# A change to a kernel

A Trainium2 kernel in raw Bass. Each change is traced through the code before it is run; then its result is given, and at the end why.

## The inputs

From the reference program:

~~~python
kernel_name = 'mk_adj_ffn_d1_adj_r2_1264e5'
_drawn_inputs = setup_inputs
def setup_inputs(seed: int=0):
    np.random.seed(seed)
    _w = jnp.asarray
    def _rec_inputs():
        import jax
        import jax.numpy as jnp
        _gk = jax.random.key(seed)
        x = -0.0002928 + 1 * jax.random.normal(jax.random.fold_in(_gk, 1), (4096, 256), jnp.float32)
        _w = (1.0 + jnp.arange(4096, dtype=jnp.float32)) ** (-0.5)
        _w = _w / _w.mean()
        _pij = jnp.clip(0.00390625 * _w[:, None] * _w[None, :], 0.0, 1.0)
        _a = jax.random.uniform(jax.random.fold_in(_gk, 2), (4096, 4096)) < _pij
        _a = jnp.logical_or(_a, jnp.swapaxes(_a, -1, -2))
        _a = jnp.logical_or(_a, jnp.eye(4096, dtype=bool))
        _af = _a.astype(jnp.float32)
        _af = _af * jax.random.uniform(jax.random.fold_in(_gk, 3), (4096, 4096), jnp.float32, 0.05, 5.41998)
        adj = _af
        return (x, adj)
    x, adj = _rec_inputs()
    def _L0_gnn_setup():
        import jax, jax.numpy as jnp
        import numpy as np
        N = 4096
        D = 256
        EPS = 1e-12
        key = jax.random.key(seed)
        k1, k2 = jax.random.split(key)
        cur = jax.random.normal(k1, (N, D), dtype=jnp.float32)
        incidence_m = jax.random.normal(k2, (N, N), dtype=jnp.float32)
        return {'cur': cur, 'incidence_m': incidence_m}
    _L0_gnn_all = _L0_gnn_setup()
    _L0_gnn_in = {k: v for k, v in _L0_gnn_all.items() if k in ()}
    del _L0_gnn_all
    def _L0_ffn_setup():
        import jax, jax.numpy as jnp
        import numpy as np
        D = 256
        F = 1024
        E = 8
        K = 2
        B, S = (2, 2048)
        key = jax.random.key(seed)
        ks = jax.random.split(key, 8)
        sd = 1.0 / np.sqrt(D)
        sf = 1.0 / np.sqrt(F)
        return {'x': jax.random.normal(ks[0], (B, S, D), dtype=jnp.float32), 'router_w': jax.random.uniform(ks[1], (D, E), jnp.float32, -sd, sd), 'router_b': jax.random.uniform(ks[2], (E,), jnp.float32, -sd, sd), 'w1': jax.random.uniform(ks[3], (E, D, F), jnp.float32, -sd, sd), 'b1': jax.random.uniform(ks[4], (E, F), jnp.float32, -sd, sd), 'w2': jax.random.uniform(ks[5], (E, F, D), jnp.float32, -sf, sf), 'b2': jax.random.uniform(ks[6], (E, D), jnp.float32, -sf, sf)}
    _L0_ffn_all = _L0_ffn_setup()
    _L0_ffn_in = {k: v for k, v in _L0_ffn_all.items() if k in ('router_w', 'router_b', 'w1', 'b1', 'w2', 'b2')}
    del _L0_ffn_all
    return {'x': x, 'adj': adj, 'L0_ffn_router_w': _L0_ffn_in['router_w'], 'L0_ffn_router_b': _L0_ffn_in['router_b'], 'L0_ffn_w1': _L0_ffn_in['w1'], 'L0_ffn_b1': _L0_ffn_in['b1'], 'L0_ffn_w2': _L0_ffn_in['w2'], 'L0_ffn_b2': _L0_ffn_in['b2']}
def setup_inputs(seed=0):
    import zlib
    import numpy as np
    out = dict(_drawn_inputs(seed))
    spreads = {}
    factors = {'L0_ffn_b1': 5.751, 'L0_ffn_b2': 4.614}
    for name, (base, spread) in spreads.items():
        noise = np.random.default_rng([zlib.crc32(name.encode()), seed]).standard_normal(out[name].shape)
        drawn = base * np.exp(spread * noise) if base else spread * noise
        out[name] = jnp.asarray(drawn.astype(out[name].dtype))
    for name, factor in factors.items():
        out[name] = (out[name] * factor).astype(out[name].dtype)
    return out
~~~

## The kernel

This version passes the check below. Parts that the changes do not touch are left out, as marked.

~~~python
from contextlib import ExitStack
import concourse.bass as bass
from concourse import mybir
ALU = mybir.AluOpType
ACT = mybir.ActivationFunctionType
AX_X = mybir.AxisListType.X
F32 = mybir.dt.float32
F32R = mybir.dt.float32r
F16 = mybir.dt.float16
BF16 = mybir.dt.bfloat16
I32 = mybir.dt.int32
U32 = mybir.dt.uint32
RADD = bass.bass_isa.ReduceOp.add
P = 128
LN_EPS = 1e-5
HEAD_EPS = 1e-12
PAD_ROWS = 2 * P
TINY = 1e-30
W_TOP = 2.0 ** 14
H_TOP = 2.0 ** 15
X_SCALE = 256.0
def is_static(v):
    return isinstance(v, int)
def wait(eng, semaphore, value):
    if is_static(value) and value <= 0:
        return
    eng.wait_ge(semaphore, value)
def gnn_moe_kernel(nc, x, adj, router_w, router_b, w1, b1, w2, b2, out):
    N, D = x.shape
    E, _, F = w1.shape
    DC = D // P
    JC = N // P
    NT = N // P
    RING = 4
    GROUPS = 4
    GJ = JC // GROUPS
    GW = GJ * P
    XCH = 4
    XROW = 2 * D + 2 * E
    ctx = ExitStack()
    with ctx:
        def sb(name, shape, dt, stack=ctx):
            return stack.enter_context(nc.sbuf_tensor(name, shape, dt))
        def ps(name, shape, dt, stack=ctx):
            return stack.enter_context(nc.psum_tensor(name, shape, dt))
        def sem(name):
            return ctx.enter_context(nc.semaphore(name))
        W = F * D // P
        WH = W // 2
        FC = F // P
        TT = 2 * P
        EXPERT_TILES = 2 * N // TT + E - 1
        HALVES = 2 * EXPERT_TILES
        LATE = 3
        EARLY = 4
        SLOTS = 2 * NT
        PADS = N + PAD_ROWS
        w_hl = nc.dram_tensor("split_weights", [E, 2, P, 2, W], F16, kind="Internal").ap()
        xtab = nc.dram_tensor("expert_inputs", [N, XROW // 2], U32, kind="Internal").ap()
        logits = sb("logits", [P, NT, E], F32)
        ident = sb("ident", [P, P], F32)
        ident16 = sb("ident16", [P, P], F16)
        w_norm = sb("w_norm", [P, 2, E], F32)
        b_norm = sb("b_norm", [P, E], F32)
# ... lines 65 to 73 left out
        ones_f = sb("ones_f", [P, P], F32)
        ones_row = sb("ones_row", [P, NT * E], F32)
        x_res = sb("x_res", [P, 2, D], F32)
        part = sb("part", [P, 2, D], F32)
        x2 = sb("x2", [P, 2, D], F32)
        xn = sb("xn", [P, 2, D], F32)
        xnT = sb("xnT", [P, DC, P], F32)
        xhl = sb("xhl", [P, 2, 2, D], F16)
        w_sq = sb("w_sq", [P, 2], F32)
        w_sum = sb("w_sum", [P, 1], F32)
        w_tot = sb("w_tot", [P, 1], F32)
        w_root = sb("w_root", [P, 1], F32)
        w_cut = sb("w_cut", [P, 1], F32)
        w_scale = sb("w_scale", [P, 1], F32)
        st2 = ctx.enter_context(ExitStack())
        cur = sb("cur", [P, JC, 2, D], F32R, st2)
        cur32 = cur[:, :, :, :].bitcast(F32)
        adj_t = sb("adj_tiles", [P, RING, N], F32, st2)
        mask = sb("mask", [P, 2, N], BF16, st2)
        inc_hi = sb("inc_hi", [P, 2, GW], F32R, st2)
        inc_lo = sb("inc_lo", [P, 2, GW], F32R, st2)
        stats = sb("stats", [P, 2, XCH, 6], F32, st2)
        mom = sb("mom", [P, 2, XCH, 2], F32, st2)
        sdev = sb("sdev", [P, 2, XCH], F32, st2)
        rstd = sb("rstd", [P, 2, XCH], F32, st2)
        nmr = sb("nmr", [P, 2, XCH // 2], F32, st2)
        eps_c = sb("eps_c", [P, 1], F32, st2)
        eps_row = sb("eps_row", [P, 1], F32, st2)
        eps_head = sb("eps_head", [P, 1], F32, st2)
        rw = sb("rw", [P, DC, E], F32, st2)
        rb = sb("rb", [P, E], F32, st2)
        b1_rows = sb("b1_rows", [E * FC, P], F32, st2)
        b1_sq = sb("b1_sq", [P, E, FC], F32, st2)
        b1_sum = sb("b1_sum", [P, E], F32, st2)
        cnt4 = sb("cnt4", [P, 2, GROUPS], F32, st2)
        cnt = sb("cnt", [P, 2], F32, st2)
        root = sb("root", [P, 2], F32, st2)
        rinv = sb("rinv", [P, 2], F32, st2)
        deg4 = sb("deg4", [P, 2, GROUPS], F32, st2)
        deg = sb("deg", [P, 2], F32, st2)
        rdeg = sb("rdeg", [P, 2], F32, st2)
        st_b = sb("st_b", [P, 6], F32, st2)
        mom_b = sb("mom_b", [P, 2], F32, st2)
        sd_b = sb("sd_b", [P, 1], F32, st2)
        rstd_b = sb("rstd_b", [P, 1], F32, st2)
        with ExitStack() as st1:
            x_in = sb("x_in", [P, 4, XCH, D], F32, st1)
            cur_f = sb("cur_f", [P, 2, XCH, D], F32, st1)
        w_in = sb("w_in", [P, 2, W], F32, st2)
        w_parts = sb("w_parts", [P, 2, W], F16, st2)
        w_junk = sb("w_junk", [P, WH], BF16, st2)
        tr_ps = ps("tr_ps", [P, 2, GW], F32, st2)
        acc_ps = ps("acc_ps", [P, 2, 2 * D], F32, st2)
        ep_ps = ps("ep_ps", [P, 512], F32, st2)
        lg_ps = ps("lg_ps", [P, 512], F32, st2)
        x_loaded = [sem(f"x_loaded{c}") for c in range(4)]
        adj_loaded = [sem(f"adj_loaded{a}") for a in range(RING)]
        res_loaded = [sem("res_loaded0"), sem("res_loaded1")]
        consts_loaded = sem("consts_loaded")
        ident_set = sem("ident_set")
        eps_set = sem("eps_set")
        constants_set = sem("constants_set")
        pool_waited = sem("pool_waited")
        ln_moments, ln_sdev, ln_scale, ln_scale_r, ln_chain = (
            sem("ln_moments"), sem("ln_sdev"), sem("ln_scale"), sem("ln_scale_r"), sem("ln_chain"))
        cur_f_ready, cur_f_ready_dve, cur_hi_ready, cur_ready = (
            sem("cur_f_ready"), sem("cur_f_ready_dve"), sem("cur_hi_ready"), sem("cur_ready"))
        mask_ready, count_ready, inc_ready = sem("mask_ready"), sem("count_ready"), sem("inc_ready")
        cnt_ready, root_ready, rinv_ready = sem("cnt_ready"), sem("root_ready"), sem("rinv_ready")
        mask_ready_pool = sem("mask_ready_pool")
        transposed, hi_ready, lo_ready, multiplied = sem("transposed"), sem("hi_ready"), sem("lo_ready"), sem("multiplied")
        deg_ready, rdeg_ready, part_ready, part_x_ready = sem("deg_ready"), sem("rdeg_ready"), sem("part_ready"), sem("part_x_ready")
        x2_ready, x2_stats, x2_moments, sd_ready, rstd_ready = (
            sem("x2_ready"), sem("x2_stats"), sem("x2_moments"), sem("sd_ready"), sem("rstd_ready"))
        xn_ready, xhi_ready, xlo_ready, xnT_psum, xnT_ready = (
            sem("xn_ready"), sem("xhi_ready"), sem("xlo_ready"), sem("xnT_psum"), sem("xnT_ready"))
        logits_psum, logits_ready = sem("logits_psum"), sem("logits_ready")
        x2_stored = [sem("x2_stored0"), sem("x2_stored1")]
        xhl_stored = [sem("xhl_stored0"), sem("xhl_stored1")]
        w_loaded = [sem("w1_loaded"), sem("w2_loaded")]
        w_squared, w_summed, w_total, w_rooted, w_norm_ready, w_cut_ready, w_scale_ready = (
            sem("w_squared"), sem("w_summed"), sem("w_total"), sem("w_rooted"), sem("w_norm_ready"), sem("w_cut_ready"),
            sem("w_scale_ready"))
        w_hi_ready, w_scaled, w_parted, w_stored = sem("w_hi_ready"), sem("w_scaled"), sem("w_parted"), sem("w_stored")
        rows_stored = sem("rows_stored")
        st2.close()
        w_res = sb("w_resident", [P, E, 2, 2, W], F16)
        bound = sb("bound", [P, E], F32)
        bound_c = sb("bound_c", [P, E], F32)
        h_scale = sb("h_scale", [P, E], F32)
        best = sb("best", [P, 2, NT], F32)
        equal = sb("equal", [P, NT, E], F32)
        ranked = sb("ranked", [P, NT, E], F32)
        first = sb("first", [P, NT], F32)
        rest = sb("rest", [P, NT, E], F32)
        chosen = sb("chosen", [P, 2, NT, E], F32)
        b2_all = sb("b2_all", [P, E, D], F32)
        ch = sb("relu_scale", [P, E], F32)
        c2 = sb("out_scale", [P, E], F32)
        b1s = sb("b1_scaled", [P, E, FC], F32)
        gather_idx = sb("gather_idx", [P, EXPERT_TILES, 2], U32)
        scatter_idx = sb("scatter_idx", [P, EXPERT_TILES, 2], U32)
        tile_expert = sb("tile_expert", [P, EXPERT_TILES], I32)
        st3 = ctx.enter_context(ExitStack())
        zero_rows = sb("zero_rows", [P, 2, D], F32, st3)
        either = sb("either", [P, E, NT], BF16, st3)
        gap = sb("gap", [P, NT], F32, st3)
        gap_exp = sb("gap_exp", [P, NT], F32, st3)
        gate_den = sb("gate_den", [P, NT], F32, st3)
        gate = sb("gate", [P, 2, NT], F32, st3)
        gated = sb("gated", [P, 2, NT, E], F32, st3)
        comb = sb("comb", [P, NT, E], F32, st3)
        running = sb("running", [P, E, NT], F32, st3)
        before = sb("before", [P, E, NT], F32, st3)
        n_tok = sb("n_tok", [P, E], F32, st3)
# ... lines 189 to 200 left out
        QS = SLOTS // 4
        lane_hot = sb("lane_hot", [P, 2, QS, P], BF16, st3)
        half_hot = sb("half_hot", [P, 2, QS, HALVES], BF16, st3)
        half_val = sb("half_val", [P, 2, QS, 2, HALVES], BF16, st3)
# ... lines 205 to 212 left out
        s_idx = sb("s_idx", [P, 2, 2], U32)
        x_t = sb("x_t", [P, 2, DC, TT], F16)
        tile_gate = sb("tile_gate", [P, 2, 2], F32)
        h_f = sb("h_f", [P, FC, TT], F32)
        h_hl = sb("h_hl", [P, 2, 2, FC, TT], F16)
        y1 = sb("y1", [P, 2, D], F32)
        y = sb("y", [P, 2, 2, D], F32)
        xt_ps = ps("xt_ps", [P, 2, DC, TT], F16)
        h_ps = ps("h_ps", [P, FC, TT], F32)
        y_ps = ps("y_ps", [P, 2, 2, D], F32)
        b1_loaded, b2_loaded, comb_stored, pads_cleared = sem("b1_loaded"), sem("b2_loaded"), sem("comb_stored"), sem("pads_cleared")
        b1_turned, b1_squared, b1_summed, b1_rooted = sem("b1_turned"), sem("b1_squared"), sem("b1_summed"), sem("b1_rooted")
        zeroed = sem("zeroed")
# ... lines 226 to 230 left out
        hot_ready, half_ready, half_lo_ready, idx_summed, routed = (
            sem("hot_ready"), sem("half_ready"), sem("half_lo_ready"), sem("idx_summed"), sem("routed"))
# ... lines 233 to 240 left out
        def spread(ap, shape):
            return ap.broadcast_to(shape)
        def experts_looped(eng, step):
            for s in range(3):
                step(s, s % 2)
            with eng.Fori(0, (EXPERT_TILES - 3) // 2) as i:
                step(i * 2 + 3, 1)
                step(i * 2 + 4, 0)
        def resident_weights(sp):
            def load(e):
                sp.dma_start(w_res[:, e, :, :, :].rearrange("p m h w -> p m (h w)"), w_hl[e].rearrange("m p h w -> p m (h w)")
                             ).then_inc(w_arrived[e % 2], 16)
            def arrived(e):
                sp.wait_ge(w_arrived[e % 2], 16 * (e // 2 + 1))
                sp.sem_inc(w_resident, 1)
            sp.wait_ge(multiplied, GROUPS * NT)
            sp.wait_ge(w_stored, 16 * 2 * (E - 2))
            for e in range(EARLY):
                load(e)
                if e >= 1:
                    arrived(e - 1)
                if e == 1:
                    sp.wait_ge(zeroed, 1)
                    sp.dma_start(out[N:PADS, :].rearrange("(h p) d -> p h d", p=P), zero_rows[:]).then_inc(pads_cleared, 16)
                    sp.dma_start(b2_all[:].rearrange("p e d -> p (e d)"),
                                 b2.rearrange("(o e) d -> o (e d)", o=1).broadcast_to([P, E * D])).then_inc(b2_loaded, 16)
                    sp.wait_ge(w_parted, 4 * E)
                    sp.dma_start(w_hl[E - 1, 1].rearrange("p h w -> p (h w)"), w_parts[:].rearrange("p h w -> p (h w)")
                                 ).then_inc(w_stored, 16)
                    sp.wait_ge(comb_ready, 1)
                    sp.dma_start(xtab[:, D:D + E].rearrange("(t p) e -> p t e", p=P), comb[:].bitcast(U32)
                                 ).then_inc(comb_stored, 16)
            arrived(EARLY - 1)
            sp.wait_ge(gathered[1], 32)
            sp.wait_ge(w_stored, 16 * 2 * E)
            for e in range(EARLY, E):
                load(e)
                arrived(e)
            sp.wait_ge(comb_stored, 16)
            sp.wait_ge(pads_cleared, 16)
        steps = [0]
        def put(ins):
            steps[0] += 1
            ins.then_inc(route, 1)
        def settle():
            nc.vector.wait_ge(route, steps[0])
        def link(ins):
            put(ins)
            settle()
        def top_two(dve, t0, t1):
            V = nc.vector
            shape = [P, t1 - t0, E]
            ts = slice(t0, t1)
            dve.wait_ge(logits_ready, t1)
# ... lines 295 to 306 left out
        def dve_routing(dve):
            V = nc.vector
# ... lines 309 to 318 left out
            link(V.tensor_tensor(before[:], running[:], totals, ALU.subtract))
            put(V.reciprocal(gate[:, 0, :], gate_den[:]))
            link(V.tensor_tensor(n_tok[:], running[:, :, NT - 1], before[:, :, 0], ALU.subtract))
            V.tensor_tensor(gate[:, 1, :], gate[:, 0, :], gap_exp[:], ALU.mult).then_inc(gates_ready, 1)
            link(V.tensor_scalar(n_pad[:], n_tok[:], float(TT - 1), None, ALU.add))
            put(V.tensor_scalar(n_tiles_i[:], n_pad[:], 8, None, ALU.arith_shift_right))
            link(V.tensor_tensor(place[:], rank_ps[:, 0:NT * E].rearrange("p (e t) -> p e t", e=E), before[:], ALU.add))
            link(V.tensor_tensor_scan(tile_end[:], ones_row[:, 0:E], n_tiles_i[:], 0.0, ALU.mult, ALU.add))
            link(V.tensor_tensor(tile_start[:], tile_end[:], n_tiles_i[:], ALU.subtract))
            link(V.scalar_tensor_tensor(offset[:], tile_start[:], float(TT), before[:, :, 0], ALU.mult, ALU.subtract))
            link(V.tensor_tensor(place2[:], place[:], spread(offset[:].rearrange("p (e o) -> p e o", o=1), [P, E, NT]), ALU.add))
            for k in range(2):
                put(V.tensor_tensor(picked[:, k, :, :], place2[:].rearrange("p e t -> p t e"), chosen[:, k, :, :], ALU.mult))
            settle()
            link(V.tensor_reduce(slot[:], picked[:], AX_X, ALU.add))
            link(V.tensor_copy(slot_i[:], slot[:].rearrange("p k t -> p (k t)")))
            put(V.tensor_scalar(slot_lo_i[:], slot_i[:], P - 1, None, ALU.bitwise_and))
            link(V.tensor_scalar(slot_hi_i[:], slot_i[:], 7, None, ALU.arith_shift_right))
            dve.wait_ge(w_stored, 16 * 2 * E)
            for q in range(4):
                if q >= 2:
                    dve.wait_ge(hot_used, q - 1)
                js = slice(q * QS, (q + 1) * QS)
                V.tensor_tensor(half_hot[:, q % 2, :, :], spread(lanes_b[:, 0:HALVES].rearrange("p (o h) -> p o h", o=1), [P, QS, HALVES]),
                                spread(slot_hi_i[:, js].rearrange("p (j o) -> p j o", o=1), [P, QS, HALVES]), ALU.is_equal
                                ).then_inc(half_ready, 1)
                V.tensor_tensor(lane_hot[:, q % 2, :, :], spread(lanes_b[:].rearrange("p (o h) -> p o h", o=1), [P, QS, P]),
                                spread(slot_lo_i[:, js].rearrange("p (j o) -> p j o", o=1), [P, QS, P]), ALU.is_equal
                                ).then_inc(hot_ready, 1)
            link(V.tensor_tensor(ended[:], spread(tile_end[:].rearrange("p (o e) -> p o e", o=1), [P, EXPERT_TILES, E]),
                                 spread(lanes[:, 0:EXPERT_TILES].rearrange("p (j o) -> p j o", o=1), [P, EXPERT_TILES, E]), ALU.is_le))
            link(V.tensor_reduce(n_ended[:], ended[:], AX_X, ALU.add))
            link(V.tensor_scalar(tile_expert[:], n_ended[:], float(E - 1), None, ALU.min))
            dve.wait_ge(idx_summed, 1)
            token = idx_ps[:, 0:HALVES].rearrange("p (j h) -> p j h", h=2)
            link(V.tensor_scalar(gather_idx[:], token, 2.0 * N, float(N - 1), ALU.add, ALU.min))
            dve.sem_inc(routed, 1)
# ... lines 356 to 366 left out
        def pe_routing(pe):
# ... lines 368 to 371 left out
            for q in range(4):
# ... lines 373 to 375 left out
                for j in range(QS):
                    for v in range(2):
                        m = nc.tensor.matmul(idx_ps[:, 0:HALVES], lane_hot[:, q % 2, j, :], half_val[:, q % 2, j, v, :],
                                             start=(q == 0 and j == 0 and v == 0), stop=(q == 3 and j == QS - 1 and v == 1))
                m.then_inc(hot_used if q < 3 else idx_summed, 1)
        def act_routing(act):
            act.wait_ge(gap_ready, 1)
            nc.scalar.activation(gap_exp[:], gap[:], ACT.Exp).then_inc(gap_exp_ready, 1)
            for q in range(4):
                act.wait_ge(half_ready, q + 1)
                if q >= 2:
                    act.wait_ge(hot_used, q - 1)
                nc.scalar.activation(half_val[:, q % 2, :, 1, :], half_hot[:, q % 2, :, :], ACT.Copy, scale=lane_col[:, 0:1]
                                     ).then_inc(half_lo_ready, 1)
# ... lines 390 to 404 left out
        def tile_e(eng, s):
            return eng.value_load(tile_expert[0:1, bass.ds(s, 1)], min_val=0, max_val=E - 1)
        def pe_experts(pe):
            pe.wait_ge(routed, 1)
            def turn(s, u):
                wait(pe, gathered[u], (s // 2 + 1) * 32 if is_static(s) else (s - u) * 16 + 32)
                wait(pe, x_t_ready, s)
                for hl in range(2):
                    for c in range(DC):
                        for half in range(2):
                            m = nc.tensor.transpose(xt_ps[:, hl, c, half * P:(half + 1) * P],
                                                    x_g[:, u, half, :].bitcast(F16)[:, hl * D + c * P:hl * D + (c + 1) * P], ident16[:])
                m.then_inc(x_turned, 1)
            def first_product(s, u):
# ... lines 419 to 447 left out
            def step(s, u):
                turn(s, u)
                if not is_static(s) or s >= 2:
                    second_product(s - 2, u)
                first_product(s, u)
# ... lines 453 to 474 left out
        def dve_experts(dve):
            dve.wait_ge(b2_loaded, 16)
            def combine(s, u):
                e = tile_e(dve, s)
                dve.wait_ge(product2, s + 1)
                wait(dve, y_ready, s)
                nc.vector.scalar_tensor_tensor(y1[:], y_ps[:, u, :, :], c2[:, bass.ds(e, 1)],
                                               spread(b2_all[:, bass.ds(e, 1), :], [P, 2, D]), ALU.mult, ALU.add
                                               ).then_inc(y1_ready, 1)
                dve.wait_ge(y1_ready, s + 1)
                wait(dve, scattered, (s - 1) * 32)
                for half in range(2):
                    m = nc.vector.tensor_scalar(y[:, u, half, :], y1[:, half, :], tile_gate[:, u, half:half + 1], None, ALU.mult)
                m.then_inc(y_ready, 1)
            def take_rows(s, u):
                dve.wait_ge(x_turned, s + 1)
                flat4 = lambda a: a.rearrange("p h c t -> p (h c t)")
                nc.vector.tensor_copy(flat4(x_t[:]), flat4(xt_ps[:])).then_inc(x_t_ready, 1)
                if not is_static(s) or s >= 2:
                    combine(s - 2, u)
                e = tile_e(dve, s)
                wait(dve, y_ready, s - 1)
                nc.vector.tensor_copy(tile_gate[:, u, :].rearrange("p (h o) -> p h o", o=1),
                                      x_g[:, u, :, :].bitcast(F32)[:, :, bass.ds(e + D, 1)]).then_inc(gate_copied, 1)
            def split_hidden(s, u):
                for h in range(2):
                    dve.wait_ge(h_hi_ready, s * 2 + h + 1)
                    fs = slice(h * FC // 2, (h + 1) * FC // 2)
                    nc.vector.tensor_tensor(h_hl[:, u, 1, fs, :], h_f[:, fs, :], h_hl[:, u, 0, fs, :], ALU.subtract
                                            ).then_inc(h_lo_ready, 1)
            def step(s, u):
                if is_static(s) and s == 0:
                    take_rows(0, 0)
                    take_rows(1, 1)
                elif not is_static(s) or s >= 2:
                    take_rows(s, u)
                split_hidden(s, u)
# ... lines 512 to 520 left out
            def gather(s, u):
                wait_apart(pool, gate_copied, s - 1)
                wait_apart(pool, x_turned, s - 1)
                nc.gpsimd.tensor_copy(g_idx[:, u, :], gather_idx[:, bass.ds(s, 1), :].rearrange("p o h -> p (o h)")
                                      ).then_inc(idx_copied, 1)
                wait_apart(pool, idx_copied, s + 1)
                for half in range(2):
                    nc.gpsimd.indirect_dma_start(x_g[:, u, half, :], None, xtab[:, :],
                                                 bass.IndirectOffsetOnAxis(ap=g_idx[:, u, half:half + 1], axis=0)
                                                 ).then_inc(gathered[u], 16)
            def scatter(s, u):
                wait_apart(pool, scattered, s * 32)
                nc.gpsimd.tensor_copy(s_idx[:, u, :], scatter_idx[:, bass.ds(s, 1), :].rearrange("p o h -> p (o h)")
                                      ).then_inc(s_idx_copied, 1)
                wait_apart(pool, s_idx_copied, s + 1)
                wait_apart(pool, y_ready, s + 1)
                for half in range(2):
                    nc.gpsimd.indirect_dma_start(out[:, :], bass.IndirectOffsetOnAxis(ap=s_idx[:, u, half:half + 1], axis=0),
                                                 y[:, u, half, :], None, compute_op=ALU.add).then_inc(scattered, 16)
            def step(s, u):
                gather(s, u)
                if not is_static(s) or s >= 3:
                    scatter(s - 3, (u + 1) % 2)
# ... lines 544 to 549 left out
        def masks_dve(t, g):
            return 4 * t + g + 1 if is_static(t) and t < 2 else t * 2 + (g + 5)
        def wait_mask(eng, t, g):
            if g < 2 or (is_static(t) and t < 2):
                eng.wait_ge(mask_ready, masks_dve(t, g))
            else:
                eng.wait_ge(mask_ready_pool, t * 2 + (g - 5))
        def tiles_looped(eng, step, first, last):
            for i in range(first):
                for u in range(4):
                    step(4 * i + u, u, i)
            with eng.Fori(first, NT // 4 - last) as i:
                for u in range(4):
                    step(i * 4 + u, u, i)
            for i in range(NT // 4 - last, NT // 4):
                for u in range(4):
                    step(4 * i + u, u, i)
        @block.sync
        def _(sp):
            def load_x(c):
                if c >= 4:
                    sp.wait_ge(cur_hi_ready, c - 3)
                sp.dma_start(x_in[:, c % 4, :, :], x[c * XCH * P:(c + 1) * XCH * P, :].rearrange("(t p) d -> p t d", p=P)
                             ).then_inc(x_loaded[c % 4], 16)
            def load_adj(t, u):
                wait(sp, transposed, GROUPS * (t - RING) + GROUPS)
                sp.dma_start(adj_t[:, u, :], adj[bass.ds(t * P, P), :]).then_inc(adj_loaded[u], 16)
            def load_res(t, u):
                wait(sp, part_x_ready, t - 1)
                sp.dma_start(x_res[:, u % 2, :], x[bass.ds(t * P, P), :]).then_inc(res_loaded[u % 2], 16)
            def load_weights(e, which):
                n = e * 2 + which
                if is_static(n) and n == 0:
                    sp.wait_ge(cur_ready, NT // XCH)
                wait(sp, w_parted, (n - 2) * 2 + 2)
                src = (w1[bass.ds(e, 1), :, :].rearrange("o (c p) f -> p (o c) f", p=P) if which == 0 else
                       w2[bass.ds(e, 1), :, :].rearrange("o (c p) d -> p (o c) d", p=P))
                sp.dma_start(w_in[:, which, :].rearrange("p (c f) -> p c f", c=DC if which == 0 else FC), src
                             ).then_inc(w_loaded[which], 16)
            def store_weights(e, which):
                sp.wait_ge(w_parted, (e * 2 + which) * 2 + 2)
                sp.dma_start(w_hl[bass.ds(e, 1), which, :, :, :].rearrange("o p h w -> p (o h) w"), w_parts[:]
                             ).then_inc(w_stored, 16)
            def step(t, u, i):
                if not is_static(t) or t + 3 < NT:
                    load_adj(t + 3, (u + 3) % 4)
                load_res(t, u)
                if u % 2 == 0:
                    if not is_static(i) or i >= 1:
                        store_weights(i - 1, u // 2)
                    load_weights(i, u // 2)
# ... lines 601 to 610 left out
        def wait_apart(pool, semaphore, value):
            if is_static(value) and value <= 0:
                return
            pool.wait_ge(semaphore, value)
            pool.sem_inc(pool_waited, 1)
        @block.gpsimd
        def _(pool):
# ... lines 618 to 621 left out
            def numbers(a, pattern, base, across):
                nc.gpsimd.iota(a, pattern, base=base, channel_multiplier=across, allow_small_or_imprecise_dtypes=True
                               ).then_inc(constants_set, 1)
# ... lines 625 to 638 left out
            for c in range(NT // XCH):
                pool.wait_ge(cur_hi_ready, c + 1)
                nc.gpsimd.tensor_tensor(cur[:, c * XCH:(c + 1) * XCH, 1, :], cur_f[:, c % 2, :, :],
                                        cur32[:, c * XCH:(c + 1) * XCH, 0, :], ALU.subtract).then_inc(cur_ready, 1)
            def sum_squares(e, which):
                n = e * 2 + which
                pool.wait_ge(w_squared, n * 2 + 2)
                nc.gpsimd.tensor_tensor(w_sum[:], w_sq[:, 0:1], w_sq[:, 1:2], ALU.add).then_inc(w_summed, 1)
                wait_apart(pool, w_summed, n + 1)
                nc.gpsimd.partition_all_reduce(w_tot[:], w_sum[:], P, RADD).then_inc(w_total, 1)
            def split_weights(e, which):
                n = e * 2 + which
                for h in range(2):
                    cols = slice(h * WH, (h + 1) * WH)
                    wait_apart(pool, w_hi_ready, n * 2 + h + 1)
                    nc.gpsimd.tensor_tensor(w_parts[:, 1, cols], w_in[:, which, cols], w_parts[:, 0, cols], ALU.subtract
                                            ).then_inc(w_parted, 1)
            def mask_of(t, u, g):
                wait_apart(pool, inc_ready, (t - 2) * GROUPS + g + 1)
                if g == 2:
                    wait_apart(pool, adj_loaded[u % 4], (t // 4 + 1) * 16 if is_static(t) else (t - u % 4) * 4 + 16)
                nc.gpsimd.tensor_scalar(mask[:, u % 2, g * GW:(g + 1) * GW], adj_t[:, u % 4, g * GW:(g + 1) * GW],
                                        0.0, None, ALU.is_gt).then_inc(mask_ready_pool, 1)
            def epilogue(t, u):
                pool.wait_ge(part_ready, t + 1)
                wait(pool, res_loaded[u % 2], (t // 2 + 1) * 16 if is_static(t) else ((t - u % 2) * 8 + 16))
                nc.gpsimd.tensor_tensor(part[:, u % 2, :], part[:, u % 2, :], x_res[:, u % 2, :], ALU.add
                                        ).then_inc(part_x_ready, 1)
            def low(t, u):
                pool.wait_ge(xhi_ready, t + 1)
                nc.gpsimd.tensor_tensor(xhl[:, u % 2, 1, :], xn[:, u % 2, :], xhl[:, u % 2, 0, :], ALU.subtract
                                        ).then_inc(xlo_ready, 1)
# ... lines 671 to 693 left out
        def _(act):
            act.dma_start(rw[:], router_w.rearrange("(c p) e -> p c e", p=P)).then_inc(consts_loaded, 16)
            act.dma_start(b1_rows[:], b1.rearrange("e (c p) -> (e c) p", p=P)).then_inc(b1_loaded, 16)
            act.dma_start(rb[:], router_b.rearrange("(o e) -> o e", o=1).broadcast_to([P, E])).then_inc(consts_loaded, 16)
            act.wait_ge(eps_set, 3)
            def ln_root(c):
                act.wait_ge(ln_moments, XCH * (c + 1))
                nc.scalar.activation(sdev[:, c % 2, :], mom[:, c % 2, :, 1], ACT.Sqrt, bias=eps_c[:, 0:1]
                                     ).then_inc(ln_sdev, 1)
            def ln_apply(c):
                act.wait_ge(ln_scale, c + 1)
                if c >= 2:
                    act.wait_ge(cur_ready, c - 1)
                for k in range(XCH // 2):
                    nc.scalar.activation(cur_f[:, c % 2, k, :], x_in[:, c % 4, k, :], ACT.Identity,
                                         bias=nmr[:, c % 2, k:k + 1], scale=rstd[:, c % 2, k:k + 1]).then_inc(cur_f_ready, 1)
                act.wait_ge(cur_f_ready, XCH // 2 * (c + 1))
                act.wait_ge(cur_f_ready_dve, XCH // 2 * (c + 1))
                nc.scalar.activation(cur[:, c * XCH:(c + 1) * XCH, 0, :], cur_f[:, c % 2, :, :], ACT.Copy
                                     ).then_inc(cur_hi_ready, 1)
            def count(t, u, g):
                wait_mask(act, t, g)
                m = mask[:, u % 2, g * GW:(g + 1) * GW]
                nc.scalar.activation(m, m, ACT.Copy, accum_out=cnt4[:, u % 2, g:g + 1]).then_inc(count_ready, 1)
            def sqrt_count(t, u):
                act.wait_ge(cnt_ready, t + 1)
                nc.scalar.activation(root[:, u % 2:u % 2 + 1], cnt[:, u % 2:u % 2 + 1], ACT.Sqrt, bias=eps_head[:, 0:1]
                                     ).then_inc(root_ready, 1)
            def split_hi(t, u, g):
                act.wait_ge(transposed, t * GROUPS + g + 1)
                wait(act, multiplied, t * GROUPS + g - 1)
                nc.scalar.activation(inc_hi[:, g % 2, :], tr_ps[:, g % 2, :], ACT.Copy).then_inc(hi_ready, 1)
            def add_half(t, u):
                b = u % 2
                act.wait_ge(multiplied, (t + 1) * GROUPS)
                act.wait_ge(rdeg_ready, t + 1)
                nc.scalar.activation(part[:, b, :], acc_ps[:, b, D:2 * D], ACT.Copy, scale=rdeg[:, b:b + 1]
                                     ).then_inc(part_ready, 1)
            def root_variance(t, u):
                act.wait_ge(x2_moments, t + 1)
                wait(act, rstd_ready, t)
                nc.scalar.activation(sd_b[:], mom_b[:, 1:2], ACT.Sqrt, bias=eps_row[:, 0:1], scale=X_SCALE ** -2
                                     ).then_inc(sd_ready, 1)
            def high(t, u):
                b = u % 2
                act.wait_ge(xn_ready, t + 1)
                if not is_static(t) or t >= 2:
                    wait(act, xhl_stored[b], (t - b) * 8)
                nc.scalar.activation(xhl[:, b, 0, :], xn[:, b, :], ACT.Copy).then_inc(xhi_ready, 1)
            def copy_transposed(t):
                act.wait_ge(xnT_psum, t + 1)
                nc.scalar.activation(xnT[:].rearrange("p c t -> p (c t)"), ep_ps[:, 0:D], ACT.Copy
                                     ).then_inc(xnT_ready, 1)
            def store(t, u):
                b = u % 2
                act.wait_ge(x2_ready, t + 1)
                act.dma_start(out[bass.ds(t * P, P), :], x2[:, b, :]).then_inc(x2_stored[b], 16)
            def store_input(t, u):
                b = u % 2
                act.wait_ge(xlo_ready, t + 1)
                act.dma_start(xtab[bass.ds(t * P, P), 0:D], xhl[:, b, :, :].rearrange("p h d -> p (h d)").bitcast(U32)
                              ).then_inc(xhl_stored[b], 16)
            def square_weights(e, which, h):
                n = e * 2 + which
                if h == 0:
                    act.wait_ge(w_loaded[which], e * 16 + 16)
                    wait(act, w_total, n)
                wait(act, w_squared, n * 2 + h)
                nc.scalar.activation(w_junk[:], w_in[:, which, h * WH:(h + 1) * WH], ACT.Square,
                                     accum_out=w_sq[:, h:h + 1]).then_inc(w_squared, 1)
            def root_weights(e, which):
                act.wait_ge(w_total, e * 2 + which + 1)
                nc.scalar.activation(w_root[:], w_tot[:], ACT.Sqrt).then_inc(w_rooted, 1)
            def high_weights(e, which, h):
                n = e * 2 + which
                act.wait_ge(w_scaled, n * 2 + h + 1)
                if h == 0:
                    wait(act, w_stored, n * 16)
                cols = slice(h * WH, (h + 1) * WH)
                nc.scalar.activation(w_parts[:, 0, cols], w_in[:, which, cols], ACT.Copy).then_inc(w_hi_ready, 1)
            def weights(u, i, g):
                if u % 2 == 0 and g >= 2 and (u == 2 or not is_static(i) or i >= 1):
                    e, which = (i, 0) if u == 2 else (i - 1, 1)
                    if g == 2:
                        root_weights(e, which)
                    else:
                        high_weights(e, which, 0)
                if u % 2 == 1 and g == 0 and (u == 3 or not is_static(i) or i >= 1):
                    high_weights(i if u == 3 else i - 1, 0 if u == 3 else 1, 1)
                if u % 2 == 1 and g % 2 == 1:
                    square_weights(i, u // 2, g // 2)
# ... lines 785 to 797 left out
            def step(t, u, i):
# ... lines 799 to 801 left out
                for g in range(GROUPS):
# ... lines 803 to 815 left out
                    if g >= 1 and ahead(2) and not start:
                        count(t + 2, u, g - 1)
                    if start and g == 3:
                        for q in range(GROUPS - 1):
                            count(2, 2, q)
                    if g == 0 and behind(2):
                        high(t - 2, u - 2)
                    if g == 2 and ahead(1):
                        sqrt_count(t + 1, u + 1)
                    if g == 2 and behind(1):
                        root_variance(t - 1, u - 1)
                        store(t - 1, u - 1)
                    if g == 2 and behind(2):
                        copy_transposed(t - 2)
                        store_input(t - 2, u - 2)
# ... lines 831 to 851 left out
        def _(dve):
            nc.vector.memset(eps_c[:], LN_EPS).then_inc(eps_set, 1)
            nc.vector.memset(eps_row[:], LN_EPS / X_SCALE ** 2).then_inc(eps_set, 1)
            nc.vector.memset(eps_head[:], HEAD_EPS ** 2).then_inc(eps_set, 1)
            def ln_stats(c):
                dve.wait_ge(x_loaded[c % 4], 16 * (c // 4 + 1))
                for k in range(XCH):
                    nc.vector.bn_stats(stats[:, c % 2, k, :], x_in[:, c % 4, k, :]).then_inc(ln_chain, 1)
                dve.wait_ge(ln_chain, XCH * (c + 1))
                for k in range(XCH):
                    nc.vector.bn_aggr(mom[:, c % 2, k, :], stats[:, c % 2, k, :]).then_inc(ln_moments, 1)
            def ln_norm(c):
                half = XCH // 2
                dve.wait_ge(ln_sdev, c + 1)
                if c >= 2:
                    dve.wait_ge(cur_ready, c - 1)
                nc.vector.reciprocal(rstd[:, c % 2, :], sdev[:, c % 2, :]).then_inc(ln_scale_r, 1)
                dve.wait_ge(ln_scale_r, c + 1)
                nc.vector.scalar_tensor_tensor(nmr[:, c % 2, :], mom[:, c % 2, 0:half, 0], -1.0, rstd[:, c % 2, 0:half],
                                               ALU.mult, ALU.mult).then_inc(ln_scale, 1)
                for k in range(half, XCH):
                    nc.vector.tensor_scalar(cur_f[:, c % 2, k, :], x_in[:, c % 4, k, :], mom[:, c % 2, k, 0:1],
                                            rstd[:, c % 2, k:k + 1], ALU.subtract, ALU.mult).then_inc(cur_f_ready_dve, 1)
            def mask_of(t, u, g):
                if g == 0:
                    dve.wait_ge(adj_loaded[u % 4], (t // 4 + 1) * 16 if is_static(t) else (t - u % 4) * 4 + 16)
                wait(dve, inc_ready, (t - 2) * GROUPS + g + 1)
                nc.vector.tensor_scalar(mask[:, u % 2, g * GW:(g + 1) * GW], adj_t[:, u % 4, g * GW:(g + 1) * GW],
                                        0.0, None, ALU.is_gt).then_inc(mask_ready, 1)
            def head_scale(t, u):
                b = u % 2
                dve.wait_ge(count_ready, (t + 1) * GROUPS)
                nc.vector.tensor_reduce(cnt[:, b:b + 1], cnt4[:, b, :], AX_X, ALU.add).then_inc(cnt_ready, 1)
            def head_scale2(t, u):
                b = u % 2
                dve.wait_ge(root_ready, t + 1)
                nc.vector.reciprocal(rinv[:, b:b + 1], root[:, b:b + 1]).then_inc(rinv_ready, 1)
            def incidence(t, u, g):
                if g == 0:
                    dve.wait_ge(rinv_ready, t + 1)
                a = adj_t[:, u % 4, g * GW:(g + 1) * GW]
                nc.vector.scalar_tensor_tensor(a, mask[:, u % 2, g * GW:(g + 1) * GW], rinv[:, u % 2:u % 2 + 1], a,
                                               ALU.mult, ALU.add, accum_out=deg4[:, u % 2, g:g + 1]).then_inc(inc_ready, 1)
            def degree(t, u):
                b = u % 2
                dve.wait_ge(inc_ready, (t + 1) * GROUPS)
                nc.vector.tensor_reduce(deg[:, b:b + 1], deg4[:, b, :], AX_X, ALU.add).then_inc(deg_ready, 1)
            def degree2(t, u):
                b = u % 2
                dve.wait_ge(deg_ready, t + 1)
                nc.vector.reciprocal(rdeg[:, b:b + 1], deg[:, b:b + 1]).then_inc(rdeg_ready, 1)
            def split_lo(t, u, g):
                dve.wait_ge(hi_ready, t * GROUPS + g + 1)
                nc.vector.tensor_tensor(inc_lo[:, g % 2, :], tr_ps[:, g % 2, :], inc_hi[:, g % 2, :].bitcast(F32),
                                        ALU.subtract).then_inc(lo_ready, 1)
            def residual(t, u):
                b = u % 2
                dve.wait_ge(part_x_ready, t + 1)
                if not is_static(t) or t >= 2:
                    wait(dve, x2_stored[b], (t - b) * 8)
                nc.vector.scalar_tensor_tensor(x2[:, b, :], acc_ps[:, b, 0:D], rdeg[:, b:b + 1], part[:, b, :],
                                               ALU.mult, ALU.add).then_inc(x2_ready, 1)
            def row_stats(t, u):
                dve.wait_ge(x2_ready, t + 1)
                wait(dve, x2_moments, t)
                nc.vector.bn_stats(st_b[:], x2[:, u % 2, :]).then_inc(x2_stats, 1)
            def moments(t):
                nc.vector.bn_aggr(mom_b[:], st_b[:]).then_inc(x2_moments, 1)
            def norm_scale(t):
                dve.wait_ge(sd_ready, t + 1)
                wait(dve, xn_ready, t)
                nc.vector.reciprocal(rstd_b[:], sd_b[:]).then_inc(rstd_ready, 1)
            def normalise(t, u):
                b = u % 2
                dve.wait_ge(rstd_ready, t + 1)
                wait(dve, xnT_psum, t - 1)
                wait(dve, xlo_ready, t - 1)
                nc.vector.tensor_scalar(xn[:, b, :], x2[:, b, :], mom_b[:, 0:1], rstd_b[:, 0:1], ALU.subtract, ALU.mult
                                        ).then_inc(xn_ready, 1)
            def weight_scale(e, which):
                n = e * 2 + which
                dve.wait_ge(w_rooted, n + 1)
                nc.vector.tensor_scalar(w_norm[:, which, bass.ds(e, 1)], w_root[:], TINY, None, ALU.max).then_inc(w_norm_ready, 1)
                nc.vector.tensor_scalar(w_cut[:], w_root[:], TINY, 1.0 / W_TOP, ALU.max, ALU.mult).then_inc(w_cut_ready, 1)
                dve.wait_ge(w_cut_ready, n + 1)
                nc.vector.reciprocal(w_scale[:], w_cut[:]).then_inc(w_scale_ready, 1)
            def scale_weights(e, which, h):
                dve.wait_ge(w_scale_ready, e * 2 + which + 1)
                cols = w_in[:, which, h * WH:(h + 1) * WH]
                nc.vector.tensor_scalar(cols, cols, w_scale[:, 0:1], None, ALU.mult).then_inc(w_scaled, 1)
            def router(t):
                dve.wait_ge(logits_psum, t + 1)
                if is_static(t) and t == 0:
                    dve.wait_ge(consts_loaded, 32)
                lt = logits[:, bass.ds(t, 1), :].rearrange("p o e -> p (o e)")
                nc.vector.scalar_tensor_tensor(lt, lg_ps[:, 0:E], 1.0 / X_SCALE, rb[:], ALU.mult, ALU.add
                                               ).then_inc(logits_ready, 1)
            ln_stats(0)
            ln_stats(1)
            ln_norm(0)
            ln_norm(1)
# ... lines 953 to 955 left out
            nc.vector.tensor_tensor(b1_sq[:], b1t[:], b1t[:], ALU.mult).then_inc(b1_squared, 1)
            dve.wait_ge(b1_squared, 2)
            nc.vector.tensor_reduce(b1_sum[:], b1_sq[:], AX_X, ALU.add).then_inc(b1_squared, 1)
            for g in range(GROUPS):
                mask_of(0, 0, g)
            ln_stats(2)
            head_scale(0, 0)
            ln_norm(2)
            ln_stats(3)
            head_scale2(0, 0)
            incidence(0, 0, 0)
            ln_norm(3)
            incidence(0, 0, 1)
            def step(t, u, i):
                start = is_static(t) and t == 0
                behind = lambda k: not is_static(t) or t >= k
                ahead = lambda k: not is_static(t) or t + k < NT
                for g in range(GROUPS):
                    split_lo(t, u, g)
                    if start and g <= 1:
                        incidence(t, u, g + 2)
                        for c in (2 * g + 4, 2 * g + 5):
                            ln_stats(c)
                        for c in (2 * g + 4, 2 * g + 5):
                            ln_norm(c)
                    if start and g == 1:
                        for q in range(GROUPS):
                            mask_of(1, 1, q)
                    if start:
                        if g == 2:
                            mask_of(2, 2, 0)
                            degree(t, u)
                            head_scale(1, 1)
                        if g == 3:
                            head_scale2(1, 1)
                            degree2(t, u)
                            incidence(1, 1, 0)
                            mask_of(2, 2, 1)
                            incidence(1, 1, 1)
                        continue
                    if g == 0:
# ... lines 997 to 1048 left out
        def _(pe):
# ... lines 1050 to 1055 left out
            def transposes(t, u, g):
                wait(pe, inc_ready, t * GROUPS + g + 1)
                wait(pe, lo_ready, t * GROUPS + g - 1)
                for j in range(GJ):
                    m = nc.tensor.transpose(tr_ps[:, g % 2, j * P:(j + 1) * P],
                                            adj_t[:, u % 4, (g * GJ + j) * P:(g * GJ + j + 1) * P], ident[:])
                m.then_inc(transposed, 1)
            def products(t, u, g):
                wait(pe, lo_ready, t * GROUPS + g + 1)
                if is_static(t) and t == 0:
                    pe.wait_ge(cur_ready, (g + 1) * GJ // XCH)
                if g == 0:
                    wait(pe, x2_ready, t - 1)
# ... lines 1069 to 1071 left out
                    def with_hi():
                        return nc.tensor.matmul(acc, inc_hi[:, g % 2, j * P:(j + 1) * P],
                                                cur[:, jc, :, :].rearrange("p h d -> p (h d)"),
                                                start=(jc == 0), stop=(jc == JC - 1))
                    def with_lo():
                        return nc.tensor.matmul(acc[:, 0:D], inc_lo[:, g % 2, j * P:(j + 1) * P], cur[:, jc, 0, :],
                                                start=False, stop=False)
# ... lines 1079 to 1085 left out
            def epilogue_transpose(t, u):
                pe.wait_ge(xn_ready, t + 1)
                wait(pe, xnT_ready, t)
                for c in range(DC):
                    m = nc.tensor.transpose(ep_ps[:, c * P:(c + 1) * P], xn[:, u % 2, c * P:(c + 1) * P], ident[:])
                m.then_inc(xnT_psum, 1)
            def epilogue_logits(t, u):
                pe.wait_ge(xnT_ready, t + 1)
                if is_static(t) and t == 0:
                    pe.wait_ge(consts_loaded, 32)
                wait(pe, logits_ready, t)
                for c in range(DC):
                    m = nc.tensor.matmul(lg_ps[:, 0:E], xnT[:, c, :], rw[:, c, :], start=(c == 0), stop=(c == DC - 1))
                m.then_inc(logits_psum, 1)
            transposes(0, 0, 0)
            def step(t, u, i):
                for g in range(GROUPS):
                    if g + 1 < GROUPS:
                        transposes(t, u, g + 1)
                    elif not is_static(t) or t + 1 < NT:
                        transposes(t + 1, u + 1, 0)
                    if g == 1 and (not is_static(t) or t >= 2):
                        epilogue_transpose(t - 2, u - 2)
                    if g == 3 and (not is_static(t) or t >= 2):
                        epilogue_logits(t - 2, u - 2)
                    products(t, u, g)
# ... lines 1112 to 1117 left out
_INS = ["x", "adj", "L0_ffn_router_w", "L0_ffn_router_b", "L0_ffn_w1", "L0_ffn_b1", "L0_ffn_w2", "L0_ffn_b2"]
def kernel(**inputs):
    import numpy as _np
    import concourse.bacc as _bacc
    from concourse.bass_utils import run_bass_kernel_spmd as _run
    nc = _bacc.Bacc("TRN2", target_bir_lowering=False, num_devices=1)
    arrays, args = {}, []
    for name in _INS:
        a = _np.ascontiguousarray(inputs[name])
        arrays[f"in_{name}_dram"] = a
        args.append(nc.dram_tensor(f"in_{name}_dram", a.shape, mybir.dt.from_np(a.dtype), kind="ExternalInput").ap())
    n, d = inputs["x"].shape
    args.append(nc.dram_tensor("out_0_dram", (n + PAD_ROWS, d), F32, kind="ExternalOutput").ap())
# ... lines 1131 to 1134 left out
~~~

## The check

Each version is built for the chip and then run in the instruction-level simulator with its race detector on. The run must end, and the outputs must be finite and agree with the reference within bounds. A version can fail by a data race, a semaphore race, a deadlock, NaN or inf, wrong values, a read of memory that it has not written, or a refusal by the build. The simulator fills memory that was never written with NaN and refuses most reads of bytes that still belong to an earlier tile.

## Change 1, to the kernel above

~~~diff
--- before.py
+++ after.py
@@ -334,7 +334,7 @@
             link(V.tensor_copy(slot_i[:], slot[:].rearrange("p k t -> p (k t)")))
             put(V.tensor_scalar(slot_lo_i[:], slot_i[:], P - 1, None, ALU.bitwise_and))
             link(V.tensor_scalar(slot_hi_i[:], slot_i[:], 7, None, ALU.arith_shift_right))
-            dve.wait_ge(w_stored, 16 * 2 * E)
+            dve.wait_ge(w_parted, 4 * E)
             for q in range(4):
                 if q >= 2:
                     dve.wait_ge(hot_used, q - 1)
@@ -971,11 +971,12 @@
                 behind = lambda k: not is_static(t) or t >= k
                 ahead = lambda k: not is_static(t) or t + k < NT
                 for g in range(GROUPS):
+                    if start and g <= 1:
+                        for c in (2 * g + 4, 2 * g + 5):
+                            ln_stats(c)
                     split_lo(t, u, g)
                     if start and g <= 1:
                         incidence(t, u, g + 2)
-                        for c in (2 * g + 4, 2 * g + 5):
-                            ln_stats(c)
                         for c in (2 * g + 4, 2 * g + 5):
                             ln_norm(c)
                     if start and g == 1:
~~~

### Trace

1. The hunks.
 - Hunk 1, `dve_routing`: the wait before the four-quarter loop changes from `w_stored >= 16*2*E` = 256 to `w_parted >= 4*E` = 32. The loop writes `half_hot` and `lane_hot`; `half_ready` releases ACT to write `half_val`.
 - Hunk 2, DVE `step`, t=0, g=0 and 1: `ln_stats(4),(5)` and `ln_stats(6),(7)` move ahead of `split_lo(0,0,g)`. They touch `stats`, `mom`, `x_in`, `x_loaded`, `ln_chain` and `ln_moments`.

2. What each semaphore means. `w_parted` counts Pool subtractions, two per matrix: 16 matrices give 32. Those instructions read `w_in` and write `w_parts`. `w_stored` counts DMAs that read `w_parts`: 16 times 16 = 256. The last of them is issued by SP in `resident_weights` after `sp.wait_ge(w_parted, 4 * E)`. At value 32 the new wait passes at the same moment the DMA becomes eligible to issue, so its read of `w_parts` is not covered.

3. Do routing buffers lie on `w_parts`? Bytes per partition are measured from the start of `st2`, taking the allocator as a stack.
 - `cur` 65536, `adj_t` 65536, `mask` 16384, `inc_hi` and `inc_lo` 8192 each: 163840.
 - Small tensors from `stats` to `rstd_b`: 1388, or 1696 if each is padded to 32.
 - `x_in` and `cur_f` are released, so `w_in` starts at 165228 (165536 padded) with 16384. `w_parts` is 181612 to 189804 (181920 to 190112 padded).

4. The second layout begins at the same place.
 - `w_res` 8*2*2*2048*2 = 131072. `bound` through `tile_expert`: 14892, with `EXPERT_TILES` = 39.
 - `zero_rows` through `n_tok`: 8352, reaching 154316.
 - Lines 189 to 200 are left out. Twelve of the routing tensors used later without a printed allocation would fit them: `n_pad`, `n_tiles_i`, `tile_end`, `tile_start`, `offset` (32 each), `place`, `place2` (1024 each), `picked` (2048), `slot`, `slot_i`, `slot_lo_i`, `slot_hi_i` (256 each). That is 5280 if they fill the twelve lines, reaching 159596.
 - `lane_hot` 8192 ends at 167788; `half_hot` 2*16*78*2 = 4992 ends at 172780; `half_val` 9984 ends at 182764 (about 182784 padded).

5. Overlaps. `lane_hot` and `half_hot` touch `w_in` only, whose last readers are covered by `w_parted` 32. `half_val` runs past 181612 by about 1150 bytes, or about 860 with padding. The tail belongs to buffer 1, the last j values, written at q=1 and q=3. The placement of the hidden tensors is inferred, but the figure survives the padding choice.

6. Does anything else order `half_val` after the last store? ACT writes it through `half_val[:, q % 2, :, 1, :]` after `half_ready` reaches q+1; for q=1 there is no `hot_used` wait. ACT's earlier `wait(act, w_stored, n * 16)` reaches only 15*16 = 240, which excludes the final store. SP waits for 256 later, only before loading the remaining experts, and the printed DVE and ACT lines take nothing from that. SP's `comb_ready` wait points from compute to SP, not back. The Trainium skill (DMA page) says only the full completion increment shows that a DMA is done; issue proves nothing. The unseen lines of `pool_routing` could hold a wait, though the removed one was the visible guard.

7. Does hunk 2 deadlock at g=0? `load_x(5)` needs `cur_hi_ready` 2, so ACT must reach `ln_apply(1)`. Product 0 needs `cur_ready` 2, and `split_hi(2)` needs `multiplied` 1, so `ln_apply(1)` must precede `split_hi(2)`. `split_hi(0)` and `split_hi(1)` need transposes whose `inc_ready` 1 and 2 were issued before the loop and whose `lo_ready` waits are 0 or less. No need for `split_lo(0)` appears.

8. And at g=1? `ln_stats(7)` needs `cur_hi_ready` 4, thus `ln_apply(3)`. `split_hi(3)` needs `multiplied` 2, product 1 needs `cur_ready` 4, so `ln_apply(3)` precedes `split_hi(3)`. Anything before that, `split_hi(2)` included, needs `lo_ready` 1 and `inc_ready` 3, both issued at g=0. The exact ACT start order is left out, but these constraints fix it enough.

9. Buffer reuse in hunk 2: `ln_stats` and `ln_norm` keep their mutual order, and `ln_norm(2)`, `ln_norm(3)` already waited on `ln_sdev` 3 and 4 before `mom` is overwritten. `split_lo` touches none of these tensors. The move is harmless.

10. Weighing: the move in hunk 2 closes. Hunk 1 leaves the final `w_stored` DMA reading `w_parts` while ACT's q=1 write into the tail of `half_val` has no printed ordering with it. An unordered DMA read against an engine write is what the detector should report first. The forecast is a data race, with doubt left by hidden allocations and waits.

Verdict before the run: it fails with a data race (chance of passing: 17 in 100).

### Result

The version failed with a data race.

~~~text
RaceCondition: Single-core race (core 0)
WRITE(half_val) without proper synchronization with prior op READ(w_parts) that updates w_stored to 256, but this WRITE only waited on w_stored >= 240. The prior op is SDMA packets on HWDGE queue of SP (qSPDynamicHW) engines 0,1,2,3,4,5,6,7,8,9,10,11,12,13,14,15 (#107 on engine 0).
Prior Instruction I-262 :  SP DMACopy wait:S[w_parted]>=32 out=[dt.float16@split_weights_set+7864320:[[4096, 128], [1, 4096]]] in=[dt.float16@w_parts_set:[[4096, 128], [1, 4096]]] queue=qSPDynamicHW mode=Copy oob_is_err=True cce_op=AluOpType.bypass single_packet=False ant_dge_precooked=True  update:S[w_stored]+=16
Current Instruction I-1598 : ACT Activation wait:S[half_ready]>=2 out=[dt.bfloat16@half_val_set+2574:[[4992, 128], [156, 16], [1, 78]]] in=[dt.bfloat16@half_hot_set+1248:[[2496, 128], [1, 1248]], 0, dt.float32@lane_col_set:[[1, 128], [1, 1]], 0] func=ActivationFunctionType.Copy  update:S[half_lo_ready]++1
~~~

## Trying a fix

Steps 5 and 6 found this: I-1598 is ACT's q=1 write (`half_ready` 2, `half_val` offset 2574 = 2496 + 78), whose only store guard reaches 240. SP's I-262 needs 256. A wait before DVE releases q=1 supplies it and leaves q=0 early.

~~~diff
--- before.py
+++ after.py
@@ -337,4 +337,6 @@
             dve.wait_ge(w_parted, 4 * E)
             for q in range(4):
+                if q == 1:
+                    dve.wait_ge(w_stored, 16 * 2 * E)
                 if q >= 2:
                     dve.wait_ge(hot_used, q - 1)
~~~

`half_ready` 2 now follows `w_stored` 256, so writes to buffer 1 of `half_val` released by it follow the DMA read. By step 5's layout buffer 0 ends near 177772, below `w_parts` at 181612. SP issues the last store without needing q=1, so no cycle appears. The risk is a left-out writer of `half_val[..., 0, :]` that does not follow `half_ready`, or a hidden tensor that shifts the layout; both look unlikely. Chance of passing: 88 in 100.

The patched version passed the check.

The run confirms that DVE's 256 wait before q=1 closes the reported race without deadlock; it was not run on a chip. The patch cures the fault, since a true completion wait precedes the write. Leaving q=0 early rests on buffer 0 of `half_val` lying clear of `w_parts`, which the trace inferred over left-out allocations; the pass bears it out for this layout. It gives up the early start of q=1 and later quarters, `half_hot` and `lane_hot` included. ACT could wait before its q=1 activation instead, but the left-out writer of `half_val[..., 0, :]` would likely need a guard too.

## Why change 1 failed

The deciding rule is the one on the DMA page of the Trainium skill: only the full completion increment shows that a DMA is done. A count that permits a DMA to issue says nothing about its reads.

Before the change, DVE waited for full completion ahead of all four quarters, and `half_ready` carried that order to ACT. With the change that order is gone, so a chip could store overwritten weight halves for the last expert; whether timing brings that about was not run.

The trace in hindsight. The forecast of the trace was right, by the right cause. Steps 5 and 6 decided it.

Step 5 is false in "`lane_hot` and `half_hot` touch `w_in` only". By the trace's own sums `lane_hot` runs from 159596 to 167788, so it starts inside `inc_lo` (155648 to 163840) and crosses the small tensors before reaching `w_in` at 165228. `half_hot` does lie in `w_in`.

Step 4 rested on left-out allocations, step 6 on left-out routing lines and steps 7 and 8 on the left-out ACT start order. The failing result settles that the two buffers overlap and that the wait is missing, but not the byte count. The patched version keeps the moved `ln_stats` and passes, so the move does not fail the check.

To carry over. When a wait on a DMA's completion is replaced by a wait on what permits that DMA to issue, add up both layouts and check whether any buffer written afterwards shares bytes with the DMA's source, or any later access touches its destination. Where one does, look for another wait that orders it after the DMA's full completion.
